# A change to a kernel

A Trainium2 kernel in raw Bass. Each change is traced through the code before it is run; then its result is given, and at the end why.

## The inputs

From the reference program:

~~~python
kernel_name = 'mk_adj_resnorm_d1_adj_r2_60206b'
_drawn_inputs = setup_inputs
def setup_inputs(seed: int=0):
    np.random.seed(seed)
    _w = jnp.asarray
    def _rec_inputs():
        import jax
        import jax.numpy as jnp
        _gk = jax.random.key(seed)
        x = 7.22e-05 + 1 * jax.random.normal(jax.random.fold_in(_gk, 1), (128, 128, 256), jnp.float32)
        _a = jax.random.bernoulli(jax.random.fold_in(_gk, 2), 0.125, (128, 128, 128))
        _a = jnp.logical_or(_a, jnp.swapaxes(_a, -1, -2))
        _a = jnp.logical_or(_a, jnp.eye(128, dtype=bool))
        _af = _a.astype(jnp.float32)
        _af = _af * jax.random.uniform(jax.random.fold_in(_gk, 3), (128, 128, 128), jnp.float32, 0.05, 1)
        adj = _af
        return (x, adj)
    x, adj = _rec_inputs()
    def _L0_gnn_setup():
        import jax, jax.numpy as jnp
        import numpy as np
        EPS_LN = 1e-05
        def hypergraph_conv(x, adj, W, b):
            N, C, _ = adj.shape
            H = (adj != 0).astype(x.dtype)
            w = adj.reshape(N, -1)[:, :C]
            xw = jnp.einsum('ncd,hd->nch', x, W)
            Dn = jnp.einsum('nce,ne->nc', H, w)
            Dn = jnp.where(Dn > 0, 1.0 / Dn, 0.0)
            Be = H.sum(axis=1)
            Be = jnp.where(Be > 0, 1.0 / Be, 0.0)
            m = Be[:, :, None] * jnp.einsum('nce,nch->neh', H, xw)
            out = Dn[:, :, None] * jnp.einsum('nce,neh->nch', H, m)
            return out + b
        def layer_norm(x, g, b):
            mu = jnp.mean(x, axis=-1, keepdims=True)
            var = jnp.var(x, axis=-1, keepdims=True)
            return (x - mu) * jax.lax.rsqrt(var + EPS_LN) * g + b
        key = jax.random.key(seed)
        ks = jax.random.split(key, 4)
        N, C, Din, Dh, Dout = (16, 512, 256, 512, 256)
        x = jax.random.normal(ks[0], (N, C, Din), dtype=jnp.float32)
        adj = jax.random.uniform(ks[1], (N, C, C), dtype=jnp.float32, minval=0.1, maxval=1.0)
        W1 = jax.random.normal(ks[2], (Dh, Din), dtype=jnp.float32) * (1.0 / np.sqrt(Din))
        b1 = jnp.zeros((Dh,), dtype=jnp.float32)
        gamma = jnp.ones((Dh,), dtype=jnp.float32)
        beta = jnp.zeros((Dh,), dtype=jnp.float32)
        W2 = jax.random.normal(ks[3], (Dout, Dh), dtype=jnp.float32) * (1.0 / np.sqrt(Dh))
        b2 = jnp.zeros((Dout,), dtype=jnp.float32)
        return {'x': x, 'adj': adj, 'W1': W1, 'b1': b1, 'gamma': gamma, 'beta': beta, 'W2': W2, 'b2': b2}
    _L0_gnn_all = _L0_gnn_setup()
    _L0_gnn_in = {k: v for k, v in _L0_gnn_all.items() if k in ('W1', 'b1', 'gamma', 'beta', 'W2', 'b2')}
    del _L0_gnn_all
    return {'x': x, 'adj': adj, 'L0_gnn_W1': _L0_gnn_in['W1'], 'L0_gnn_b1': _L0_gnn_in['b1'], 'L0_gnn_gamma': _L0_gnn_in['gamma'], 'L0_gnn_beta': _L0_gnn_in['beta'], 'L0_gnn_W2': _L0_gnn_in['W2'], 'L0_gnn_b2': _L0_gnn_in['b2']}
def setup_inputs(seed=0):
    import zlib
    import numpy as np
    out = dict(_drawn_inputs(seed))
    spreads = {'L0_gnn_b1': (0.0, 0.1),
     'L0_gnn_gamma': (1.0, 0.2),
     'L0_gnn_beta': (0.0, 0.1),
     'L0_gnn_b2': (0.0, 0.545)}
    factors = {}
    for name, (base, spread) in spreads.items():
        noise = np.random.default_rng([zlib.crc32(name.encode()), seed]).standard_normal(out[name].shape)
        drawn = base * np.exp(spread * noise) if base else spread * noise
        out[name] = jnp.asarray(drawn.astype(out[name].dtype))
    for name, factor in factors.items():
        out[name] = (out[name] * factor).astype(out[name].dtype)
    return out
~~~

## The kernel

This version passes the check below. Parts that the changes do not touch are left out, as marked.

~~~python
import concourse.bass as bass
from concourse import mybir
from contextlib import ExitStack
F32 = mybir.dt.float32
F32R = mybir.dt.float32r
BF16 = mybir.dt.bfloat16
ALU = mybir.AluOpType
ACT = mybir.ActivationFunctionType
AX = mybir.AxisListType
P = 128
LN_EPS = 1e-5
TINY = 1.1754944e-38
def hypergraph_block(nc, x, adj, w1, b1, gamma, beta, w2, b2, out):
    graphs, nodes, d_in = x.shape
    d_hid = w1.shape[0]
    assert nodes == P and d_in == w2.shape[0]
    DB = d_in // P
    HB = d_hid // P
    G4 = 512 // P
    GROUPS = graphs // G4
    PAIRS = GROUPS // 2
    ctx = ExitStack()
    with ctx:
        def sb(name, shape, dt=F32):
            return ctx.enter_context(nc.sbuf_tensor(name, shape, dt))
        def sem(name):
# ... lines 27 to 33 stand in the diff
        eps = sb("eps", [P, 2])
        zeros = sb("zeros", [P, 2])
        w1_rows = sb("w1_rows", [P, HB, d_in])
        w2_rows = sb("w2_rows", [P, DB, d_hid])
# ... lines 38 to 47 stand in the diff
        t_col = sb("t_col", [P, DB])
        t_wide = sb("t_wide", [P, DB, P])
        b1_col = sb("b1_col", [P, HB])
        b2_half = sb("b2_half", [P, 2, d_in])
        t_all = sb("t_all", [P, d_in])
        edge_w = sb("edge_w", [P, graphs])
        edge_rest = sb("edge_rest", [P, 2, graphs])
        edge_parts = sb("edge_parts", [P, 3 * graphs], BF16)
        w1_hi = sb("w1_hi", [P, DB, d_hid], F32R)
        w1_lo = sb("w1_lo", [P, DB, d_hid], F32R)
        w2_hi = sb("w2_hi", [P, HB, d_in], F32R)
        w2_lo = sb("w2_lo", [P, HB, d_in], F32R)
        adj_sb = sb("adj_sb", [P, 2, G4, P])
        x_sb = sb("x_sb", [P, 2, G4, d_in])
        xb_sb = sb("xb_sb", [P, 2, G4, d_in])
        at_hi = sb("at_hi", [P, 2, G4, P], F32R)
        at_lo = sb("at_lo", [P, 2, G4, P], F32R)
        out_sb = sb("out_sb", [P, 2, G4, d_in])
# ... lines 66 to 78 left out
        h_sb = sb("h_sb", [P, HB, G4 * P])
        h_hi = sb("h_hi", [P, HB, G4 * P], F32R)
        h_lo = sb("h_lo", [P, HB, G4 * P], F32R)
        at_sb = sb("at_sb", [P, G4, P])
        v_sb = sb("v_sb", [P, G4, d_in])
        v_hi = sb("v_hi", [P, G4, d_in], F32R)
        v_lo = sb("v_lo", [P, G4, d_in], F32R)
        z_sb = sb("z_sb", [P, G4, d_in])
        h_stats = sb("h_stats", [P, G4, 6])
        h_mv = sb("h_mv", [P, G4, 2])
        h_var = sb("h_var", [P, G4])
        h_rstd = sb("h_rstd", [P, G4])
        z_stats = sb("z_stats", [P, G4, 6])
        z_mv = sb("z_mv", [P, G4, 2])
        z_var = sb("z_var", [P, G4])
        z_rstd = sb("z_rstd", [P, G4])
        z_scaled_mean = sb("z_scaled_mean", [P, G4])
        z_shift = sb("z_shift", [P, G4])
        bank = [ctx.enter_context(nc.psum_tensor(f"bank{i}", [P, 512], F32)) for i in range(8)]
        ps_hid = bank[0:2]
        ps_v = bank[2:4]
# ... lines 100 to 113 stand in the diff
        zeroed = sem("zeroed")
        consts = sem("consts")
        edge_turned = sem("edge_turned")
        edge_split = sem("edge_split")
# ... lines 118 to 125 stand in the diff
        w2_hi_ready = sem("w2_hi_ready")
        w2_lo_ready = sem("w2_lo_ready")
        t_prep = sem("t_prep")
        t_spread = sem("t_spread")
        t_ready = sem("t_ready")
        inc_turned = sem("inc_turned")
        sums_done = sem("sums_done")
        scaled_turned = sem("scaled_turned")
        at_done = sem("at_done")
        u_done = sem("u_done")
        hid_done = sem("hid_done")
        ht_done = sem("ht_done")
        v_done = sem("v_done")
        y_done = sem("y_done")
# ... lines 140 to 143 left out
        v_hi_ready = sem("v_hi_ready")
        u_hi_ready = sem("u_hi_ready")
        h_ready = sem("h_ready")
# ... lines 147 to 162 left out
        out_ready = sem("out_ready")
# ... lines 164 to 166 left out
        v_lo_ready = sem("v_lo_ready")
# ... lines 168 to 170 left out
        z_rstd_ready = sem("z_rstd_ready")
# ... lines 172 to 175 left out
        out_dram = out.rearrange("n c d -> c n d")
        def wait(eng, s, value):
            if not isinstance(value, int) or value > 0:
                eng.wait_ge(s, value)
        def grp(k, off):
            return 2 * k + off
# ... lines 182 to 185 left out
        def before_last(k, off):
            return isinstance(k, int) and k == PAIRS - 1 and off == 0
        def over_groups(eng, iteration):
            iteration(0, 0, True, False)
            iteration(0, 1, False, False)
            with eng.Fori(1, PAIRS - 1) as k:
                for off in range(2):
                    iteration(k, off, False, False)
            iteration(PAIRS - 1, 0, False, False)
            iteration(PAIRS - 1, 1, False, True)
        block = ctx.enter_context(nc.Block())
        @block.sync
        def _(sp):
            def load_adj(k, off):
                sp.dma_start(adj_sb[:, off % 2], adj_dram[:, bass.ds(graph0(k, off), G4)]
                             ).then_inc(adj_in[off % 2], 16)
            def load_x(k, off):
                sp.dma_start(x_sb[:, off % 2], x_dram[:, bass.ds(graph0(k, off), G4)]
                             ).then_inc(x_in[off % 2], 16)
            def store(k, off):
                wait(sp, out_ready, G4 * (grp(k, off) + 1))
                sp.dma_start(out_dram[:, bass.ds(graph0(k, off), G4)], out_sb[:, off % 2]
                             ).then_inc(stored[off % 2], 16)
            load_adj(0, 0)
# ... lines 210 to 218 stand in the diff
                g = grp(k, off)
                if not (last or before_last(k, off)):
                    wait(sp, inc_ready, g + 1)
                    load_adj(k, off + 2)
                    wait(sp, u_done, DB * (g + 1))
                    wait(sp, xb_ready, 2 * (g + 1))
                    load_x(k, off + 2)
# ... lines 226 to 239 stand in the diff
            nc.gpsimd.memset(eps[:, :], LN_EPS)
            nc.gpsimd.memset(zeros[:, :], 0.0)
            pool.wait_ge(zeroed, 2)
            for m in (ident, ident_bf):
                nc.gpsimd.affine_select(out=m[:, :], in_=m[:, :], compare_op=ALU.not_equal, fill=1.0,
                                        base=0, pattern=[[-1, P]], channel_multiplier=1).then_inc(consts, 1)
            def residual(k, off, q):
                g, p = grp(k, off), off % 2
                wait(pool, x_in[p], loads(k, off))
                wait(pool, z_ready, 2 * (g - 2) + q + 1)
                nc.gpsimd.tensor_tensor(xb_sb[:, p, 2 * q:2 * q + 2], x_sb[:, p, 2 * q:2 * q + 2],
                                        b2_half[:, :, :], ALU.add).then_inc(xb_ready, 1)
            def edge_columns(k, off):
                g = grp(k, off)
# ... lines 254 to 256 left out
            def rstd(k, off, q, mv, mv_ready, var, eps_done, r, r_ready):
                n = 2 * grp(k, off) + q
                cols = slice(2 * q, 2 * q + 2)
                wait(pool, mv_ready, 2 * n + 2)
                nc.gpsimd.tensor_tensor(var[:, cols], mv[:, cols, 1], eps[:, :], ALU.add
# ... lines 262 to 265 left out
            def low_at(k, off):
                g, p = grp(k, off), off % 2
                wait(pool, at_hi_ready, g + 1)
                wait(pool, y_done, 2 * (g - 1))
                nc.gpsimd.tensor_tensor(at_lo[:, p], at_sb[:, :], at_hi[:, p].bitcast(F32), ALU.subtract
                                        ).then_inc(at_lo_ready, 1)
            def low_v(k, off, q):
                g, n = grp(k, off), 2 * grp(k, off) + q
                rows = slice(2 * q, 2 * q + 2)
                wait(pool, v_hi_ready, n + 1)
                wait(pool, y_done, 2 * (g - 1) + q + 1)
                nc.gpsimd.tensor_tensor(v_lo[:, rows], v_sb[:, rows], v_hi[:, rows].bitcast(F32), ALU.subtract
                                        ).then_inc(v_lo_ready, 1)
            def h_scale(k, off, q):
                wait(pool, v_ready, G4 * (grp(k, off) - 1) + 2 * q + 2)
                rstd(k, off, q, h_mv, h_mv_ready, h_var, h_eps, h_rstd, h_rstd_ready)
# ... lines 282 to 287 stand in the diff
                                        ).then_inc(z_mean_scaled, 1)
                wait(pool, z_mean_scaled, n + 1)
                nc.gpsimd.tensor_tensor(z_shift[:, cols], zeros[:, :], z_scaled_mean[:, cols], ALU.subtract
                                        ).then_inc(z_shift_ready, 1)
# ... lines 292 to 299 stand in the diff
                residual(k, off, 0)
                residual(k, off, 1)
                if not first:
                    low_v(k, off - 1, 1)
                    z_scale(k, off - 1, 0)
                if not last:
                    if not before_last(k, off):
                        edge_columns(k, off + 2)
                    low_at(k, off + 1)
# ... lines 309 to 318 stand in the diff
        def _(act):
            def h_block(k, off, hb):
                g = grp(k, off)
                wait(act, hid_done, HB * g + hb + 1)
                if hb == 0:
                    wait(act, v_done, G4 * g)
                    wait(act, ht_done, G4 * g)
                    wait(act, h_lo_ready, HB * g)
                nc.scalar.activation(h_sb[:, hb], ps_hid[hb % 2][:, :], ACT.Relu, bias=b1_col[:, hb:hb + 1]
                                     ).then_inc(h_ready, 1)
                nc.scalar.activation(h_hi[:, hb], ps_hid[hb % 2][:, :], ACT.Relu, bias=b1_col[:, hb:hb + 1]
                                     ).then_inc(h_hi_ready, 1)
            def copy_inc_t(k, off):
                g = grp(k, off)
                wait(act, inc_turned, g + 1)
                wait(act, at_done, g)
                nc.scalar.activation(inc_t_bf[:, :, :], ps_adj[:, 0:256].bitcast(BF16), ACT.Copy)
                nc.scalar.activation(inc_t[:, :, :], ps_adj[:, 0:256].bitcast(BF16), ACT.Copy
                                     ).then_inc(inc_t_ready, 1)
            def copy_at(k, off):
                g = grp(k, off)
# ... lines 340 to 342 left out
                nc.scalar.activation(at_sb[:, :, :], ps_adj[:, :], ACT.Copy).then_inc(at_ready, 1)
                wait(act, y_done, 2 * (g - 1))
                nc.scalar.activation(at_hi[:, off % 2], ps_adj[:, :], ACT.Copy).then_inc(at_hi_ready, 1)
            def v_high(k, off, q):
                g, rows = grp(k, off), slice(2 * q, 2 * q + 2)
                wait(act, v_ready, G4 * g + 2 * q + 2)
                wait(act, y_done, 2 * (g - 1) + q + 1)
                nc.scalar.activation(v_hi[:, rows], v_sb[:, rows], ACT.Copy).then_inc(v_hi_ready, 1)
            def u_high(k, off):
                g = grp(k, off)
                wait(act, hid_done, HB * g)
                for db in range(DB):
                    wait(act, u_done, DB * g + db + 1)
                    nc.scalar.activation(u_hi[:, db], ps_hid[db][:, :], ACT.Copy).then_inc(u_hi_ready, 1)
            def normalise(k, off, q):
                g, p = grp(k, off), off % 2
                wait(act, z_shift_ready, 2 * g + q + 1)
                wait(act, stored[p], loads(k, off - 2))
                for b in (2 * q, 2 * q + 1):
                    nc.scalar.activation(out_sb[:, p, b], z_sb[:, b], ACT.Identity, scale=z_rstd[:, b:b + 1],
                                         bias=z_shift[:, b:b + 1]).then_inc(out_ready, 1)
            act.wait_ge(edge_turned, 1)
            nc.scalar.activation(edge_w[:, :], ps_rows[:, 0:graphs], ACT.Copy).then_inc(edge_split, 1)
            copy_inc_t(0, 0)
# ... lines 367 to 381 stand in the diff
                h_block(k, off, 1)
                if not first:
                    v_high(k, off - 1, 1)
                h_block(k, off, 2)
                h_block(k, off, 3)
                if not last:
                    copy_at(k, off + 1)
# ... lines 389 to 400 stand in the diff
                g, p = grp(k, off), off % 2
                wait(dve, adj_in[p], loads(k, off))
                wait(dve, inc_turned, g)
                wait(dve, scaled_ready, g)
                nc.vector.tensor_scalar(inc_bf[:, :, :], adj_sb[:, p], 0.0, None, ALU.not_equal
                                        ).then_inc(inc_ready, 1)
            def inverses(k, off):
                g = grp(k, off)
                wait(dve, sums_done, g + 1)
                wait(dve, scaled_t_ready, g)
                wait(dve, scaled_ready, g)
                nc.vector.tensor_scalar(safe[:, 0:G4], ps_adj[:, 0:G4], 1.0, None, ALU.max).then_inc(sums_safe, 1)
                nc.vector.tensor_reduce(d_sum[:, :], ps_adj[:, G4:G4 + 3 * G4].rearrange("p (j w) -> p j w", w=3),
                                        AX.X, ALU.add).then_inc(d_summed, 1)
# ... lines 415 to 422 left out
                nc.vector.tensor_tensor(d_inv[:, :], inv[:, G4:2 * G4], d_pos[:, :], ALU.mult
                                        ).then_inc(d_inv_ready, 1)
            def scale(k, off):
                g = grp(k, off)
                wait(dve, d_inv_ready, g + 1)
                wait(dve, scaled_turned, g)
                for j in range(G4):
                    last = nc.vector.tensor_scalar(scaled[:, j], inc_bf[:, j], d_inv[:, j:j + 1], None, ALU.mult)
                last.then_inc(scaled_ready, 1)
            def scale_t(k, off):
                g = grp(k, off)
                wait(dve, scaled_turned, g + 1)
                wait(dve, at_done, g)
                nc.vector.tensor_tensor(scaled_t[:, :, :], ps_adj[:, :].rearrange("p (j i) -> p j i", i=P),
                                        inv[:, 0:G4].unsqueeze(2).broadcast_to([P, G4, P]), ALU.mult
                                        ).then_inc(scaled_t_ready, 1)
            def u_low(k, off, db):
                wait(dve, u_hi_ready, DB * grp(k, off) + db + 1)
                nc.vector.tensor_tensor(u_lo[:, db], ps_hid[db][:, :], u_hi[:, db].bitcast(F32),
                                        ALU.subtract).then_inc(u_lo_ready, 1)
            def h_low(k, off, hb):
                g = grp(k, off)
                wait(dve, h_ready, HB * g + hb + 1)
                wait(dve, h_hi_ready, HB * g + hb + 1)
                nc.vector.tensor_tensor(h_lo[:, hb], h_sb[:, hb], h_hi[:, hb].bitcast(F32),
                                        ALU.subtract).then_inc(h_lo_ready, 1)
            def h_variance(k, off, b):
                n = G4 * grp(k, off) + b
                wait(dve, ht_done, n + 1)
                wait(dve, h_rstd_ready, 2 * (grp(k, off) - 1) + b // 2 + 1)
# ... lines 453 to 456 left out
            def v_rows(k, off, q):
                g = grp(k, off)
                wait(dve, h_rstd_ready, 2 * g + q + 1)
                wait(dve, v_done, G4 * g + 2 * q + 2)
                wait(dve, v_lo_ready, 2 * (g - 1) + q + 1)
                for b in (2 * q, 2 * q + 1):
                    nc.vector.scalar_tensor_tensor(v_sb[:, b], ps_v[q][:, (b % 2) * d_in:(b % 2 + 1) * d_in],
                                                   h_rstd[:, b:b + 1], t_all[:, :], ALU.mult, ALU.add
                                                   ).then_inc(v_ready, 1)
            def z_rows(k, off, q):
                g, p, n = grp(k, off), off % 2, 2 * grp(k, off) + q
                wait(dve, y_done, n + 1)
                wait(dve, xb_ready, n + 1)
                wait(dve, out_ready, G4 * (g - 1) + 2 * q + 2)
                nc.vector.scalar_tensor_tensor(z_sb[:, 2 * q:2 * q + 2].rearrange("p a d -> p (a d)"),
                                               xb_sb[:, p, 2 * q:2 * q + 2].rearrange("p a d -> p (a d)"),
                                               2.0, ps_y[:, :], ALU.mult, ALU.add).then_inc(z_ready, 1)
            def z_moments(k, off, q):
                g, n = grp(k, off), 2 * grp(k, off) + q
                wait(dve, z_ready, n + 1)
                wait(dve, z_rstd_ready, 2 * (g - 1) + q + 1)
                for b in (2 * q, 2 * q + 1):
                    nc.vector.bn_stats(z_stats[:, b], z_sb[:, b]).then_inc(z_stats_ready, 1)
                for b in (2 * q, 2 * q + 1):
                    wait(dve, z_stats_ready, G4 * g + b + 1)
                    dve.sem_inc(stats_seen, 1)
                    nc.vector.bn_aggr(z_mv[:, b], z_stats[:, b]).then_inc(z_mv_ready, 1)
            incidence(0, 0)
            dve.wait_ge(edge_split, 1)
            parts = edge_parts[:, :].rearrange("p (n w) -> p w n", w=3)
            rest = edge_w[:, :]
            for i in range(3):
                nc.vector.tensor_copy(parts[:, i], rest).then_inc(edge_split, 1)
                if i < 2:
                    dve.wait_ge(edge_split, 2 * i + 2)
                    nc.vector.tensor_tensor(edge_rest[:, i], rest, parts[:, i], ALU.subtract).then_inc(edge_split, 1)
                    dve.wait_ge(edge_split, 2 * i + 3)
                    rest = edge_rest[:, i]
# ... lines 495 to 523 stand in the diff
            for i in range(2):
# ... lines 525 to 544 stand in the diff
                    scale(k, off + 1)
                if not first:
                    v_rows(k, off - 1, 1)
                wait(dve, v_done, G4 * grp(k, off))
                h_low(k, off, 0)
# ... lines 550 to 564 stand in the diff
                    z_rows(k, off - 1, 1)
                if not last:
                    u_low(k, off + 1, 0)
                h_variance(k, off, 1)
                if not last:
                    u_low(k, off + 1, 1)
                if not first:
                    z_moments(k, off - 1, 1)
                if not (last or before_last(k, off)):
                    incidence(k, off + 2)
                h_variance(k, off, 2)
# ... lines 576 to 585 stand in the diff
                g = grp(k, off)
                wait(pe, inc_ready, g + 1)
                wait(pe, at_hi_ready, g)
                for j in range(G4):
                    last = nc.tensor.transpose(ps_adj[:, j * 64:(j + 1) * 64].bitcast(BF16), inc_bf[:, j],
                                               ident_bf[:, :])
                last.then_inc(inc_turned, 1)
            def sums(k, off):
                wait(pe, inc_t_ready, grp(k, off) + 1)
                wait(pe, group_w_ready, grp(k, off) + 1)
                for j in range(G4):
                    nc.tensor.matmul(ps_adj[:, j:j + 1], inc_bf[:, j], ones_bf[:, :], start=True, stop=True)
                for j in range(G4):
                    last = nc.tensor.matmul(ps_adj[:, G4 + 3 * j:G4 + 3 * j + 3], inc_t_bf[:, j],
                                            group_w[:, 3 * j:3 * j + 3], start=True, stop=True)
                last.then_inc(sums_done, 1)
            def turn_scaled(k, off):
                wait(pe, scaled_ready, grp(k, off) + 1)
                for j in range(G4):
                    last = nc.tensor.transpose(ps_adj[:, j * P:(j + 1) * P], scaled[:, j], ident[:, :])
                last.then_inc(scaled_turned, 1)
            def make_at(k, off):
                wait(pe, scaled_t_ready, grp(k, off) + 1)
# ... lines 609 to 612 left out
            def make_u(k, off):
                g, p = grp(k, off), off % 2
                wait(pe, at_ready, g + 1)
                wait(pe, x_in[p], loads(k, off))
                wait(pe, h_hi_ready, HB * g)
                for db in range(DB):
                    for j in range(G4):
                        last = nc.tensor.matmul(ps_hid[db][:, j * P:(j + 1) * P],
                                                x_sb[:, p, j, db * P:(db + 1) * P], at_sb[:, j],
                                                start=True, stop=True)
                    last.then_inc(u_done, 1)
            def hidden(k, off, hb):
                g = grp(k, off)
                cols = slice(hb * P, (hb + 1) * P)
                acc = ps_hid[hb % 2]
                if hb == 0:
                    wait(pe, u_lo_ready, DB * g + 1)
                    wait(pe, u_hi_ready, DB * g + DB)
                elif hb >= 2:
                    wait(pe, h_hi_ready, HB * g + hb - 1)
                terms = [(w, u_hi, db) for db in range(DB) for w in (w1_hi, w1_lo)]
                terms += [(w1_hi, u_lo, db) for db in range(DB)]
                for i, (w, u, db) in enumerate(terms):
                    if hb == 0 and i == len(terms) - 1:
                        wait(pe, u_lo_ready, DB * g + DB)
                    last = nc.tensor.matmul(acc[:, :], w[:, db, cols], u[:, db], start=(i == 0),
                                            stop=(i == len(terms) - 1))
# ... lines 640 to 649 stand in the diff
            def second(k, off, b):
                g = grp(k, off)
                nodes_b = slice(b * P, (b + 1) * P)
                acc = ps_v[b // 2][:, (b % 2) * d_in:(b % 2 + 1) * d_in]
                if b % 2 == 0:
                    wait(pe, v_ready, G4 * (g - 1) + b + 2)
                for hb in range(HB):
                    if b == 0:
                        wait(pe, h_hi_ready, HB * g + hb + 1)
                    terms = [(h_hi, w2_hi), (h_hi, w2_lo), (h_lo, w2_hi)]
                    for i, (h, w) in enumerate(terms):
                        if b == 0 and i == 2:
                            wait(pe, h_lo_ready, HB * g + hb + 1)
                        last = nc.tensor.matmul(acc, h[:, hb, nodes_b], w[:, hb], start=(hb == 0 and i == 0),
                                                stop=(hb == HB - 1 and i == 2))
                last.then_inc(v_done, 1)
            def mix(k, off, q):
                g, p = grp(k, off), off % 2
                wait(pe, v_hi_ready, 2 * g + q + 1)
                wait(pe, z_ready, 2 * g + q)
                wait(pe, v_lo_ready, 2 * g + q + 1)
                wait(pe, at_lo_ready, g + 1)
                for b in (2 * q, 2 * q + 1):
                    terms = [(at_hi, v_hi), (at_lo, v_hi), (at_hi, v_lo)]
                    for i, (a, v) in enumerate(terms):
                        last = nc.tensor.matmul(ps_y[:, (b % 2) * d_in:(b % 2 + 1) * d_in], a[:, p, b], v[:, b],
                                                start=(i == 0), stop=(i == len(terms) - 1))
                last.then_inc(y_done, 1)
            pe.wait_ge(consts, 2)
            turn_incidence(0, 0)
            pe.wait_ge(first_rows_in, 16)
            nc.tensor.transpose(ps_rows[:, 0:graphs], first_rows[:, :], ident[:, :]).then_inc(edge_turned, 1)
            pe.wait_ge(w1_in, 16)
            for db in range(DB):
                for hb in range(HB):
                    last = nc.tensor.transpose(ps_w[db][:, hb * P:(hb + 1) * P],
# ... lines 686 to 700 stand in the diff
            pe.wait_ge(w1_lo_ready, DB)
            pe.wait_ge(w2_centring, 2 + DB)
            for hb in range(HB):
                for db in range(DB):
                    at = (hb % 2) * d_in + db * P
# ... lines 706 to 722 stand in the diff
                    mix(k, off - 1, 0)
                hidden(k, off, 2)
                if not last:
                    turn_scaled(k, off + 1)
                hidden(k, off, 3)
# ... lines 728 to 746 stand in the diff
_INS = ["x", "adj", "L0_gnn_W1", "L0_gnn_b1", "L0_gnn_gamma", "L0_gnn_beta", "L0_gnn_W2", "L0_gnn_b2"]
def kernel(**inputs):
    import numpy as np
    import concourse.bacc as bacc
    from concourse.bass_utils import run_bass_kernel_spmd as run
    nc = bacc.Bacc("TRN2", target_bir_lowering=False, num_devices=1)
    arrays, args = {}, []
    for name in _INS:
        a = np.ascontiguousarray(inputs[name])
        arrays[f"in_{name}"] = a
        args.append(nc.dram_tensor(f"in_{name}", a.shape, mybir.dt.from_np(a.dtype), kind="ExternalInput").ap())
    out = nc.dram_tensor("out", arrays["in_x"].shape, F32, kind="ExternalOutput").ap()
# ... lines 759 to 761 left out
~~~

## The check

Each version is built for the chip and then run in the instruction-level simulator with its race detector on. The run must end, and the outputs must be finite and agree with the reference within bounds. A version can fail by a data race, a semaphore race, a deadlock, NaN or inf, wrong values, a read of memory that it has not written, or a refusal by the build. The simulator fills memory that was never written with NaN and refuses most reads of bytes that still belong to an earlier tile.

## Change 1, to the kernel above

~~~diff
--- before.py
+++ after.py
@@ -27,7 +27,6 @@
             return ctx.enter_context(nc.semaphore(name))
         ident = sb("ident", [P, P])
         ident_bf = sb("ident_bf", [P, P], BF16)
-        ones_row = sb("ones_row", [1, P])
         ones_sq = sb("ones_sq", [P, P])
         ones_bf = sb("ones_bf", [P, 1], BF16)
         minus_half = sb("minus_half", [P, 2])
@@ -38,10 +37,9 @@
         w2_scaled = sb("w2_scaled", [P, DB, d_hid])
         w2_centred = sb("w2_centred", [P, DB, d_hid])
         w2_beta = sb("w2_beta", [P, DB, d_hid])
-        gamma_row = sb("gamma_row", [1, d_hid])
-        beta_row = sb("beta_row", [1, d_hid])
-        b1_row = sb("b1_row", [1, d_hid])
-        b2_row = sb("b2_row", [1, d_in])
+        gamma_all = sb("gamma_all", [P, d_hid])
+        beta_all = sb("beta_all", [P, d_hid])
+        b2_all = sb("b2_all", [P, d_in])
         first_rows = sb("first_rows", [P, P])
         w2_sum = sb("w2_sum", [P, DB])
         w2_mean = sb("w2_mean", [P, DB])
@@ -100,14 +98,15 @@
         ps_ht = bank[4:6]
         ps_adj = bank[6]
         ps_y = bank[7]
-        ps_gamma, ps_beta = bank[2], bank[7]
         ps_rows = bank[5]
         ps_w = bank[3:5]
-        B1_AT, B2_AT = graphs, d_in
         first_rows_in = sem("first_rows_in")
         w1_in = sem("w1_in")
         w2_in = sem("w2_in")
-        rows_in = sem("rows_in")
+        gamma_in = sem("gamma_in")
+        beta_in = sem("beta_in")
+        b1_in = sem("b1_in")
+        b2_in = sem("b2_in")
         adj_in = [sem(f"adj_in{p}") for p in range(2)]
         x_in = [sem(f"x_in{p}") for p in range(2)]
         stored = [sem(f"stored{p}") for p in range(2)]
@@ -118,8 +117,7 @@
         w1_turned = sem("w1_turned")
         w1_hi_ready = sem("w1_hi_ready")
         w1_lo_ready = sem("w1_lo_ready")
-        rows_spread = sem("rows_spread")
-        b_ready = sem("b_ready")
+        b2_ready = sem("b2_ready")
         w2_scaling = sem("w2_scaling")
         w2_centring = sem("w2_centring")
         w2_turned = sem("w2_turned")
@@ -210,9 +208,11 @@
             sp.dma_start(first_rows[:, :], adj[:, 0, :]).then_inc(first_rows_in, 16)
             sp.dma_start(w1_rows[:, :, :], w1.rearrange("(b p) d -> p b d", p=P)).then_inc(w1_in, 16)
             load_x(0, 0)
-            for row, values in ((gamma_row, gamma), (b1_row, b1), (b2_row, b2), (beta_row, beta)):
-                sp.dma_start(row[:, :], values.rearrange("(a n) -> a n", a=1)).then_inc(rows_in, 16)
             sp.dma_start(w2_rows[:, :, :], w2.rearrange("(b p) h -> p b h", p=P)).then_inc(w2_in, 16)
+            for row, values, arrived in ((gamma_all, gamma, gamma_in), (beta_all, beta, beta_in),
+                                         (b2_all, b2, b2_in)):
+                sp.dma_start(row[:, :], values.partition_broadcast(P)).then_inc(arrived, 16)
+            sp.dma_start(b1_col[:, :], b1.rearrange("(b p) -> p b", p=P)).then_inc(b1_in, 16)
             load_adj(0, 1)
             load_x(0, 1)
             def iteration(k, off, first, last):
@@ -226,14 +226,17 @@
                 if not first:
                     store(k, off - 1)
             over_groups(sp, iteration)
-            store(PAIRS - 1, 1)
-            for p in range(2):
-                sp.wait_ge(stored[p], 16 * PAIRS)
+            p, n0 = 1, graphs - G4
+            for q in range(2):
+                sp.wait_ge(out_ready, n0 + 2 * q + 2)
+                sp.dma_start(out_dram[:, n0 + 2 * q:n0 + 2 * q + 2], out_sb[:, p, 2 * q:2 * q + 2]
+                             ).then_inc(stored[p], 16)
+            sp.wait_ge(stored[0], 16 * PAIRS)
+            sp.wait_ge(stored[1], 16 * PAIRS + 16)
         @block.gpsimd
         def _(pool):
             nc.gpsimd.memset(ident[:, :], 0.0).then_inc(zeroed, 1)
             nc.gpsimd.memset(ident_bf[:, :], 0.0).then_inc(zeroed, 1)
-            nc.gpsimd.memset(ones_row[:, :], 1.0)
             nc.gpsimd.memset(ones_sq[:, :], 1.0)
             nc.gpsimd.memset(ones_bf[:, :], 1.0)
             nc.gpsimd.memset(minus_half[:, :], -0.5)
@@ -282,6 +285,8 @@
             def z_scale(k, off, q):
                 wait(pool, out_ready, G4 * (grp(k, off) - 1) + 2 * q + 2)
                 rstd(k, off, q, z_mv, z_mv_ready, z_var, z_eps, z_rstd, z_rstd_ready)
+                if k == PAIRS - 1 and off == 1:
+                    return
                 n, cols = 2 * grp(k, off) + q, slice(2 * q, 2 * q + 2)
                 wait(pool, z_rstd_ready, n + 1)
                 nc.gpsimd.tensor_tensor(z_scaled_mean[:, cols], z_mv[:, cols, 0], z_rstd[:, cols], ALU.mult
@@ -292,8 +297,15 @@
             pool.wait_ge(edge_split, 6)
             edge_columns(0, 0)
             edge_columns(0, 1)
+            for row, arrived, product, done in ((gamma_all, gamma_in, w2_scaled, w2_scaling),
+                                                (beta_all, beta_in, w2_beta, t_prep)):
+                pool.wait_ge(w2_in, 16)
+                pool.wait_ge(arrived, 16)
+                for db in range(DB):
+                    nc.gpsimd.tensor_tensor(product[:, db], w2_rows[:, db], row[:, :], ALU.mult
+                                            ).then_inc(done, 1)
             low_at(0, 0)
-            pool.wait_ge(b_ready, 2)
+            pool.wait_ge(b2_ready, 2)
             def iteration(k, off, first, last):
                 if not first:
                     h_scale(k, off - 1, 1)
@@ -309,10 +321,10 @@
                 h_scale(k, off, 0)
                 if not first:
                     z_scale(k, off - 1, 1)
-                low_v(k, off, 0)
+                if not last:
+                    low_v(k, off, 0)
             over_groups(pool, iteration)
             h_scale(PAIRS - 1, 1, 1)
-            low_v(PAIRS - 1, 1, 1)
             z_scale(PAIRS - 1, 1, 0)
             z_scale(PAIRS - 1, 1, 1)
         @block.scalar
@@ -367,15 +379,17 @@
             act.wait_ge(w1_turned, 1)
             for db in range(DB):
                 nc.scalar.activation(w1_hi[:, db], ps_w[db][:, :], ACT.Copy).then_inc(w1_hi_ready, 1)
+            act.wait_ge(b2_in, 16)
+            for a in range(2):
+                nc.scalar.activation(b2_half[:, a], b2_all[:, :], ACT.Copy, scale=0.5).then_inc(b2_ready, 1)
             copy_at(0, 0)
             u_high(0, 0)
             act.wait_ge(w2_turned, 1)
             for i in range(2):
                 nc.scalar.activation(w2_hi[:, 2 * i:2 * i + 2], ps_w[i][:, :], ACT.Copy).then_inc(w2_hi_ready, 1)
-            act.wait_ge(b_ready, 3)
+            copy_inc_t(0, 1)
+            act.wait_ge(b1_in, 16)
             def iteration(k, off, first, last):
-                if not last:
-                    copy_inc_t(k, off + 1)
                 h_block(k, off, 0)
                 if not (isinstance(k, int) and k == 0):
                     normalise(k, off - 2, 1)
@@ -389,12 +403,12 @@
                     u_high(k, off + 1)
                 if not first:
                     normalise(k, off - 1, 0)
+                if not (last or before_last(k, off)):
+                    copy_inc_t(k, off + 2)
                 v_high(k, off, 0)
             over_groups(act, iteration)
             normalise(PAIRS - 1, 0, 1)
             v_high(PAIRS - 1, 1, 1)
-            for q in range(2):
-                normalise(PAIRS - 1, 1, q)
         @block.vector
         def _(dve):
             def incidence(k, off):
@@ -495,29 +509,26 @@
             inverses(0, 0)
             scale(0, 0)
             incidence(0, 1)
-            dve.wait_ge(rows_spread, 1)
-            dve.wait_ge(w2_in, 16)
-            for db in range(DB):
-                nc.vector.tensor_tensor(w2_scaled[:, db], w2_rows[:, db], ps_gamma[:, :], ALU.mult
-                                        ).then_inc(w2_scaling, 1)
             scale_t(0, 0)
+            dve.wait_ge(w2_scaling, DB)
+            nc.vector.tensor_reduce(w2_sum[:, :], w2_scaled[:, :, :], AX.X, ALU.add).then_inc(w2_centring, 1)
             dve.wait_ge(w1_hi_ready, DB)
             for db in range(DB):
                 nc.vector.tensor_tensor(w1_lo[:, db], ps_w[db][:, :], w1_hi[:, db].bitcast(F32),
                                         ALU.subtract).then_inc(w1_lo_ready, 1)
-            dve.wait_ge(w2_scaling, DB)
-            nc.vector.tensor_reduce(w2_sum[:, :], w2_scaled[:, :, :], AX.X, ALU.add).then_inc(w2_centring, 1)
             dve.wait_ge(w2_centring, 1)
             nc.vector.tensor_scalar(w2_mean[:, :], w2_sum[:, :], 1.0 / d_hid, None, ALU.mult
                                     ).then_inc(w2_centring, 1)
-            for a in range(2):
-                nc.vector.tensor_scalar(b2_half[:, a], ps_rows[:, B2_AT:B2_AT + d_in], 0.5, None, ALU.mult
-                                        ).then_inc(b_ready, 1)
-            nc.vector.tensor_copy(b1_col[:, :], ps_rows[:, B1_AT:B1_AT + HB]).then_inc(b_ready, 1)
             dve.wait_ge(w2_centring, 2)
             for db in range(DB):
                 nc.vector.tensor_scalar(w2_centred[:, db], w2_scaled[:, db], w2_mean[:, db:db + 1], None,
                                         ALU.subtract).then_inc(w2_centring, 1)
+            dve.wait_ge(t_prep, DB)
+            nc.vector.tensor_reduce(t_col[:, :], w2_beta[:, :, :], AX.X, ALU.add).then_inc(t_prep, 1)
+            dve.wait_ge(t_prep, DB + 1)
+            for db in range(DB):
+                nc.vector.tensor_scalar(t_wide[:, db], ones_sq[:, :], t_col[:, db:db + 1], None, ALU.mult
+                                        ).then_inc(t_prep, 1)
             for db in range(DB):
                 u_low(0, 0, db)
             dve.wait_ge(w2_hi_ready, 2)
@@ -525,20 +536,21 @@
                 nc.vector.tensor_tensor(w2_lo[:, 2 * i:2 * i + 2], ps_w[i][:, :],
                                         w2_hi[:, 2 * i:2 * i + 2].bitcast(F32), ALU.subtract
                                         ).then_inc(w2_lo_ready, 1)
-            def beta_row_sums():
-                for db in range(DB):
-                    nc.vector.tensor_tensor(w2_beta[:, db], w2_rows[:, db], ps_beta[:, :], ALU.mult
-                                            ).then_inc(t_prep, 1)
-                dve.wait_ge(t_prep, DB)
-                nc.vector.tensor_reduce(t_col[:, :], w2_beta[:, :, :], AX.X, ALU.add).then_inc(t_prep, 1)
-                dve.wait_ge(t_prep, DB + 1)
-                for db in range(DB):
-                    nc.vector.tensor_scalar(t_wide[:, db], ones_sq[:, :], t_col[:, db:db + 1], None, ALU.mult
-                                            ).then_inc(t_prep, 1)
-            def keep_t():
-                dve.wait_ge(t_spread, 1)
-                nc.vector.tensor_copy(t_all[:, :], ps_rows[:, 0:d_in]).then_inc(t_ready, 1)
-                dve.wait_ge(t_ready, 1)
+            dve.wait_ge(t_spread, 1)
+            nc.vector.tensor_copy(t_all[:, :], ps_rows[:, 0:d_in]).then_inc(t_ready, 1)
+            dve.wait_ge(t_ready, 1)
+            def low_v_last(q):
+                rows = slice(2 * q, 2 * q + 2)
+                dve.wait_ge(v_hi_ready, 2 * (GROUPS - 1) + q + 1)
+                dve.wait_ge(y_done, 2 * (GROUPS - 2) + q + 1)
+                nc.vector.tensor_tensor(v_lo[:, rows], v_sb[:, rows], v_hi[:, rows].bitcast(F32), ALU.subtract
+                                        ).then_inc(v_lo_ready, 1)
+            def normalise_last(q):
+                dve.wait_ge(z_rstd_ready, 2 * (GROUPS - 1) + q + 1)
+                dve.wait_ge(stored[1], 16 * (PAIRS - 1))
+                for b in (2 * q, 2 * q + 1):
+                    nc.vector.tensor_scalar(out_sb[:, 1, b], z_sb[:, b], z_mv[:, b, 0:1], z_rstd[:, b:b + 1],
+                                            ALU.subtract, ALU.mult).then_inc(out_ready, 1)
             def iteration(k, off, first, last):
                 if not last:
                     inverses(k, off + 1)
@@ -550,15 +562,11 @@
                 h_low(k, off, 1)
                 if not last:
                     scale_t(k, off + 1)
-                if first:
-                    beta_row_sums()
                 h_low(k, off, 2)
                 if not first:
                     z_rows(k, off - 1, 0)
                 h_low(k, off, 3)
-                if first:
-                    keep_t()
-                else:
+                if not first:
                     z_moments(k, off - 1, 0)
                 h_variance(k, off, 0)
                 if not first:
@@ -576,10 +584,15 @@
                 v_rows(k, off, 0)
                 h_variance(k, off, 3)
             over_groups(dve, iteration)
+            low_v_last(0)
             v_rows(PAIRS - 1, 1, 1)
-            for q in range(2):
-                z_rows(PAIRS - 1, 1, q)
-                z_moments(PAIRS - 1, 1, q)
+            z_rows(PAIRS - 1, 1, 0)
+            low_v_last(1)
+            z_moments(PAIRS - 1, 1, 0)
+            z_rows(PAIRS - 1, 1, 1)
+            z_moments(PAIRS - 1, 1, 1)
+            normalise_last(0)
+            normalise_last(1)
         @block.tensor
         def _(pe):
             def turn_incidence(k, off):
@@ -640,10 +653,10 @@
                 last.then_inc(hid_done, 1)
             def turn_h(k, off, b):
                 n = G4 * grp(k, off) + b
-                if b == 0:
-                    wait(pe, h_ready, HB * grp(k, off) + HB)
                 wait(pe, h_stats_ready, n - 1)
                 for hb in range(HB):
+                    if b == 0:
+                        wait(pe, h_ready, HB * grp(k, off) + hb + 1)
                     last = nc.tensor.transpose(ps_ht[b % 2][:, hb * P:(hb + 1) * P],
                                                h_sb[:, hb, b * P:(b + 1) * P], ident[:, :])
                 last.then_inc(ht_done, 1)
@@ -686,15 +699,6 @@
                                                w1_rows[:, hb, db * P:(db + 1) * P], ident[:, :])
             last.then_inc(w1_turned, 1)
             sums(0, 0)
-            pe.wait_ge(rows_in, 64)
-            pe.wait_ge(edge_split, 1)
-            for hb in range(HB):
-                nc.tensor.matmul(ps_rows[:, B1_AT + hb:B1_AT + hb + 1], b1_row[:, hb * P:(hb + 1) * P],
-                                 ones_row[:, 0:1], start=True, stop=True)
-            nc.tensor.matmul(ps_rows[:, B2_AT:B2_AT + d_in], ones_row[:, :], b2_row[:, :], start=True, stop=True)
-            nc.tensor.matmul(ps_beta[:, :], ones_row[:, :], beta_row[:, :], start=True, stop=True)
-            nc.tensor.matmul(ps_gamma[:, :], ones_row[:, :], gamma_row[:, :], start=True, stop=True
-                             ).then_inc(rows_spread, 1)
             turn_scaled(0, 0)
             make_at(0, 0)
             make_u(0, 0)
@@ -706,17 +710,18 @@
                     last = nc.tensor.transpose(ps_w[hb // 2][:, at:at + P],
                                                w2_centred[:, db, hb * P:(hb + 1) * P], ident[:, :])
             last.then_inc(w2_turned, 1)
-            def spread_t():
-                pe.wait_ge(t_prep, 2 * DB + 1)
-                for db in range(DB):
-                    last = nc.tensor.matmul(ps_rows[:, db * P:(db + 1) * P], t_wide[:, db], ident[:, :],
-                                            start=True, stop=True)
-                last.then_inc(t_spread, 1)
+            turn_incidence(0, 1)
+            pe.wait_ge(t_prep, 2 * DB + 1)
+            pe.wait_ge(edge_split, 1)
+            for db in range(DB):
+                last = nc.tensor.matmul(ps_rows[:, db * P:(db + 1) * P], t_wide[:, db], ident[:, :],
+                                        start=True, stop=True)
+            last.then_inc(t_spread, 1)
             def iteration(k, off, first, last):
-                if not last:
-                    turn_incidence(k, off + 1)
+                if not (last or first):
+                    sums(k, off + 1)
                 hidden(k, off, 0)
-                if not last:
+                if first:
                     sums(k, off + 1)
                 hidden(k, off, 1)
                 if not first:
@@ -728,19 +733,22 @@
                 if not last:
                     make_at(k, off + 1)
                 if first:
-                    spread_t()
                     pe.wait_ge(w2_lo_ready, 2)
+                    pe.wait_ge(t_ready, 1)
                 turn_h(k, off, 0)
+                turn_h(k, off, 1)
                 second(k, off, 0)
                 if not first:
                     mix(k, off - 1, 1)
                 if not last:
                     make_u(k, off + 1)
-                if first:
-                    pe.wait_ge(t_ready, 1)
-                for b in range(1, G4):
-                    turn_h(k, off, b)
-                    second(k, off, b)
+                turn_h(k, off, 2)
+                second(k, off, 1)
+                turn_h(k, off, 3)
+                if not (last or before_last(k, off)):
+                    turn_incidence(k, off + 2)
+                second(k, off, 2)
+                second(k, off, 3)
             over_groups(pe, iteration)
             mix(PAIRS - 1, 1, 0)
             mix(PAIRS - 1, 1, 1)
~~~

### Trace

1. Hunks in order.
 - SBUF: `ones_row` and four `[1, n]` rows go; `gamma_all`, `beta_all`, `b2_all` arrive.
 - PSUM: the names `ps_gamma` (bank 2) and `ps_beta` (bank 7) go.
 - Semaphores: `rows_in`, `rows_spread`, `b_ready` go; `gamma_in`, `beta_in`, `b1_in`, `b2_in`, `b2_ready` arrive.
 - SP: broadcast loads, a direct `b1_col` load, a last store in two halves on `stored[1]`.
 - Pool: `w2_scaled` and `w2_beta` products, early return in `z_scale`, last group's `low_v` dropped.
 - ACT: `b2_half`, `copy_inc_t` one step earlier, last group's `normalise` dropped.
 - DVE: products removed, `t_*` moved to the prologue, `low_v_last`, `normalise_last`.
 - PE: row matmuls removed; `spread_t` and `turn_incidence` earlier; `sums`, `turn_h` reordered.

2. Space and constants. Removed per partition: 512 + 3·2048 + 1024 = 7680 bytes. Added: 2048 + 2048 + 1024 = 5120. Usage falls. `gamma_all` and `beta_all` are each `[P, 512]` against `w2_rows[:, db]` of 512. `b2_all` is 256 wide, matching `b2_half[:, a]`. All Pool operands are SBUF, so the ban on GpSimd touching PSUM is respected.

3. `b1_col` comes from `b1.rearrange("(b p) -> p b", p=P)`, destination `[128, 4]`. The source's last dim steps 128 elements. The Trainium skill's DMA page says a strided last dim lowers to one descriptor per element: 512 in all, 32 per engine over 16 engines plus completion, far below 65,535. That makes it slow but legal there. `act.wait_ge(b1_in, 16)` precedes the first `h_block`. Whether the builder wants an explicit allowance is not shown.

4. Prologue values. Pool increments `w2_scaling` to 2 and `t_prep` to 2, after `w2_in` and each row's own semaphore. DVE waits `w2_scaling` 2, then makes `w2_centring` 1, 2, 4; PE waits `2 + DB` = 4. DVE takes `t_prep` 2, 3, 5; PE waits `2 * DB + 1` = 5. Counts agree. Can DVE's increments satisfy its own wait for Pool's two? No: its first follows `dve.wait_ge(t_prep, DB)`.

5. Bank 5. The removed row matmuls held `pe.wait_ge(edge_split, 1)`, which protected ACT's read of `ps_rows[:, 0:graphs]`. The new spread has that same wait before its first matmul. DVE's own `edge_split` increments come only after ACT's first one, so value 1 means the ACT copy. `turn_h(0, 0, 1)` now writes bank 5 before `second(0)`; `pe.wait_ge(t_ready, 1)` moved ahead of `turn_h(k, off, 0)`, after DVE copied `t_all`. Bank 4 is held by `pe.wait_ge(w2_lo_ready, 2)`. Both covered.

6. Prologue cycle? Pool's products follow `edge_columns(0, 1)`, whose waits are left out. If they need `sums(0, 0)`, PE reaches that without anything from the products. `low_at(0, 0)` needs ACT's `copy_at(0, 0)`, which needs `b2_in` and `make_at(0, 0)`; DVE issues `scale_t(0, 0)` before waiting for `w2_scaling`. ACT's `copy_inc_t(0, 1)` needs `inc_turned` 2; PE issues `turn_incidence(0, 1)` after the w2 transposes, needing `inc_ready` 2 (DVE, before `scale_t`) and `at_hi_ready` 1. No loop.

7. `ps_adj` rotation, middle group g. PE: `sums(g+1)`, `turn_scaled(g+1)`, `make_at(g+1)`, then `turn_incidence(g+2)`. The last waits `inc_ready` g+3 and `at_hi_ready` g+2. `copy_at` writes `at_sb` first and then signals `at_hi_ready`, so both reads of bank 6 finish first (ScalarE is strict FIFO). `copy_inc_t(g+2)` waits `inc_turned` g+3 and `at_done` g+2, so `inc_t` is no longer being read by `make_at(g+1)`. `sums(g+2)`, next iteration, waits `inc_t_ready` g+3 before it overwrites the bank. `incidence(g+2)` waits `inc_turned` g+2 and `scaled_ready` g+2; the latter follows `sums_done` g+2, so `inc_bf` is free.

8. Does moving `turn_incidence(g+2)` ahead of `second(2)` hang? It needs DVE's `incidence(g+2)`, after `h_variance` 0 and 1, `z_rows(g-1, 1)`, both `u_low(g+1)` and `z_moments`. These need `turn_h` 0 and 1, `mix(g-1, 1)` and `make_u(g+1)`, all earlier on PE. `turn_h(3)` waits `h_stats_ready` 4g+2, which the two variances before `incidence` supply if they count one per row. `load_adj(g+2)` on SP follows `store(g-2)`, hence ACT's `normalise(g-2, 1)`, directly after `h_block(g, 0)`. ACT's `copy_inc_t(g+2)` sits before `v_high(g, 0)`; nothing leading to `turn_incidence(g+2)` needs `v_high(g, 0)`. No cycle. First trip: `sums(1)` follows `hidden(0)`, whose inputs are in the ACT and DVE prologues. Last two: group 30 skips through `before_last`, 31 through `last`.

9. `turn_h` with the per-`hb` wait: hb uses `HB*g + hb + 1`, exactly the `h_sb[:, hb]` read. Banks alternate; `turn_h(1)` waits 4g, `turn_h(2)` 4g+1. The following `h_block` still waits `ht_done` and `v_done`.

10. `v_lo_ready` now has two producers. Pool ends at 62 with `low_v(30, 1)`. Could DVE's 63rd come first? DVE passed `z_rows(30, 1)`, which waits `y_done` 62, and that `mix` waited `v_lo_ready` 62. Ordered. `low_v_last(0)` then gives 63 for `mix(31, 0)`. `z_rows(31, 0)` gives `z_ready` 63; `v_rows(31, 1)`, `v_high(31, 1)` and `low_v_last(1)` give 64 for `mix(31, 1)`. Each is queued before its consumer, so the tail advances.

11. `out_ready` also has two producers. ACT stops at 124. DVE's `normalise_last` follows `z_rows(31, 1)`, which waits 4·30 + 4 = 124. So DVE's increments are 125 to 128, and SP's waits 126 and 128 mean the right rows. Slot 1 is free by `stored[1]` ≥ 240, fifteen odd stores. The end waits are 256 for `stored[0]` and 15·16 + 32 = 272 = `16 * PAIRS + 16`: correct, and both final DMAs must finish.

12. `normalise_last` operands: `z_mv` and `z_rstd` are fp32 `[P, 1]` scalars of one dtype. `z_mv` is DVE's own write; Pool's `wait(pool, mv_ready, 2 * n + 2)` precedes `z_rstd_ready`, so that wait orders it. The value (z − mean)·rstd equals scale plus shift. Nobody waits for the last `z_shift_ready` values after ACT's calls went.

13. `if k == PAIRS - 1 and off == 1` lacks the `isinstance` guard of `before_last`. Inside the loop `z_scale` receives off −1 or 0, so even a truthy comparison cannot return early. Only a comparison that cannot be used as a boolean would stop the build, and no printed line shows that.

14. Weighing: no printed line gives a race, hang or wrong number. The riskiest new access is `turn_h(0, 0, 1)` into bank 5, closed by the moved `pe.wait_ge(t_ready, 1)`; next is the shared `out_ready`, closed by `z_rows`' wait for 124. What remains is build acceptance of the strided `b1` load and the bare comparison. The forecast is a pass.

Verdict before the run: it passes the check (chance of passing: 80 in 100).

### Result

The version was refused by the build.

~~~text
ValueError: Your last dimension for in_L0_gnn_b1 ap.ap=[[1, 128], [128, 4]] isn't contiguous! This results in O(n) DMAs for 1 element each. Fix or silence with `dma_start(..., allow_slow_non_contiguous=True)` or `with nc.allow_non_contiguous_dma(reason=...)`, which add [1, 1] padding
  line 767, in kernel: hypergraph_block(nc, *args, out)
  line 195, in hypergraph_block: @block.sync
  line 215, in _: sp.dma_start(b1_col[:, :], b1.rearrange("(b p) -> p b", p=P)).then_inc(b1_in, 16)
~~~

## Trying a fix

Step 3 found the load and step 14 kept its acceptance open. The message's source `[[1, 128], [128, 4]]` is that view of `b1`: last step 128, one element per transfer. A repair can load contiguous rows and turn them on chip; `allow_slow_non_contiguous` would only silence the refusal.

~~~diff
--- before.py
+++ after.py
@@ -46,4 +46,5 @@
         t_col = sb("t_col", [P, DB])
         t_wide = sb("t_wide", [P, DB, P])
+        b1_rows = sb("b1_rows", [HB, P])
         b1_col = sb("b1_col", [P, HB])
         b2_half = sb("b2_half", [P, 2, d_in])
@@ -213,5 +214,5 @@
                                          (b2_all, b2, b2_in)):
                 sp.dma_start(row[:, :], values.partition_broadcast(P)).then_inc(arrived, 16)
-            sp.dma_start(b1_col[:, :], b1.rearrange("(b p) -> p b", p=P)).then_inc(b1_in, 16)
+            sp.dma_start(b1_rows[:, :], b1.rearrange("(b p) -> b p", p=P)).then_inc(b1_in, 16)
             load_adj(0, 1)
             load_x(0, 1)
@@ -389,5 +390,5 @@
                 nc.scalar.activation(w2_hi[:, 2 * i:2 * i + 2], ps_w[i][:, :], ACT.Copy).then_inc(w2_hi_ready, 1)
             copy_inc_t(0, 1)
-            act.wait_ge(b1_in, 16)
+            act.wait_ge(t_ready, 2)
             def iteration(k, off, first, last):
                 h_block(k, off, 0)
@@ -538,6 +539,7 @@
                                         ).then_inc(w2_lo_ready, 1)
             dve.wait_ge(t_spread, 1)
+            nc.vector.tensor_copy(b1_col[:, :], ps_rows[:, d_in:d_in + HB]).then_inc(t_ready, 1)
             nc.vector.tensor_copy(t_all[:, :], ps_rows[:, 0:d_in]).then_inc(t_ready, 1)
-            dve.wait_ge(t_ready, 1)
+            dve.wait_ge(t_ready, 2)
             def low_v_last(q):
                 rows = slice(2 * q, 2 * q + 2)
@@ -714,4 +716,7 @@
             pe.wait_ge(t_prep, 2 * DB + 1)
             pe.wait_ge(edge_split, 1)
+            pe.wait_ge(b1_in, 16)
+            nc.tensor.matmul(ps_rows[:, d_in:d_in + HB], b1_rows[:, :], ident[0:HB, 0:HB],
+                             start=True, stop=True)
             for db in range(DB):
                 last = nc.tensor.matmul(ps_rows[:, db * P:(db + 1) * P], t_wide[:, db], ident[:, :],
@@ -735,5 +740,5 @@
                 if first:
                     pe.wait_ge(w2_lo_ready, 2)
-                    pe.wait_ge(t_ready, 1)
+                    pe.wait_ge(t_ready, 2)
                 turn_h(k, off, 0)
                 turn_h(k, off, 1)
~~~

The source is now four contiguous rows of 128, and one matmul with the identity yields `b1_col`. Columns 256 to 259 of bank 5 are clear of `t_all`. ACT and PE wait for `t_ready` 2, and nothing before those copies needs `h_block`, so no cycle is seen. Space still falls: 5632 bytes added against 7680 removed. A second build refusal, perhaps at the bare comparison with `k`, or a race hidden by the first message remains possible, but a pass is likelier. Chance of passing: 79 in 100.

The patched version was refused by the build.

~~~text
ValueError: Cannot take boolean of RuntimeValue at compile time! Try & or | instead
  line 327, in _: over_groups(pool, iteration)
  line 192, in over_groups: iteration(k, off, False, False)
  line 317, in iteration: z_scale(k, off - 1, 0)
  line 289, in z_scale: if k == PAIRS - 1 and off == 1:
~~~

### A second try, on top of the first

The first fault is gone: the `b1` load is no longer refused, and a second refusal that it hid now shows. The message's chain is `over_groups(pool, iteration)`, then the loop's `iteration(k, off, False, False)`, then `z_scale(k, off - 1, 0)`. There `k` comes from `eng.Fori(1, PAIRS - 1)`, so `k == PAIRS - 1` is a runtime value, and Python's `and` must take its boolean before it looks at `off`. Step 13 saw the bare comparison and left that question open. The change's early return in `z_scale` set it off. A repair has to decide while building and return only for the last group, which is always called with the integer `PAIRS - 1`. The `isinstance` test of `before_last` does this. The other printed comparisons of `k` with `PAIRS - 1` or 0 already carry it.

~~~diff
--- before.py
+++ after.py
@@ -287,5 +287,5 @@
                 wait(pool, out_ready, G4 * (grp(k, off) - 1) + 2 * q + 2)
                 rstd(k, off, q, z_mv, z_mv_ready, z_var, z_eps, z_rstd, z_rstd_ready)
-                if k == PAIRS - 1 and off == 1:
+                if isinstance(k, int) and k == PAIRS - 1 and off == 1:
                     return
                 n, cols = 2 * grp(k, off) + q, slice(2 * q, 2 * q + 2)
~~~

For a loop value `isinstance` is false and `and` stops before the comparison; in the loop `off` is -1 or 0 here, so no return is lost. The two tail calls still return early, after `rstd` gives `z_rstd_ready` 63 and 64 for `normalise_last`. No count moves. Left is what the build hid: the small matmul with four contraction rows, and races in the reordered queues. The traced waits cover both, so a pass is likely. Chance of passing: 83 in 100.

The patched version passed the check.

The run confirms that the patched version builds and passes in the simulator; it was not run on a chip. For the check, the patch cures both refusals. It gives up the direct load of `b1_col`, and ACT's first `h_block` now also waits for the copy of `t_all`, which it does not read. The count of one `z_rstd_ready` increment per `rstd` call, on which the second try relies, rests on lines that are left out. The merged `t_ready` count was tested only together with the rest.

## Why change 1 failed

Two build rules decide the case, both taken from the messages. In a raw Bass kernel like this one, a DMA whose last dimension is not contiguous is refused unless it carries an explicit allowance. A comparison with a loop's runtime value has no Python boolean while the kernel is built, and `and` asks for one.

Before the change, `values.rearrange("(a n) -> a n", a=1)` kept the row contiguous and TensorE formed the column; `isinstance(k, int)` stood before the printed tests of `k`.

On a chip. The build refuses this version, so no program exists and nothing reaches a chip.

The trace in hindsight. The forecast of a pass in step 14 was wrong. Step 3 stopped short. It found the last dim's step of 128 and counted 512 descriptors correctly, then judged only the limit of 65,535 and wrote "slow but legal". It left open whether the builder wants an allowance, which "is not shown", and step 14 ranked that as a residue under a pass. The replaced `b1_row` load pointed the other way: it kept its last dim contiguous and paid for matmuls to turn it into a column.

Step 13 stopped short too. It argued that the bare comparison could not return early inside the loop, which is true but comes too late, since the build must first take its boolean. It said that "no printed line shows that" such a comparison stops the build. The printed guards in `before_last` and before ACT's `normalise` were the hint: each tests `isinstance(k, int)` first.

Steps 5, 10 and 11, on bank 5 and on the counters with two producers, hold in the simulator.

To carry over. When a change replaces an on-chip transpose by a DMA through a rearranged DRAM view, write out the view's step and count pairs: in a raw Bass kernel like this one, a last dim with a step above 1 and a count above 1 needs an explicit allowance, or the build refuses it. When it adds an `if` on a loop index, check whether the index can be a runtime value: Python's `if` and `and` take its boolean at build time, which the build refuses. Where the case to catch always comes with a plain integer, as here, a type guard put first avoids this.
